# A change to a kernel

A Trainium2 kernel in raw Bass. Each change is traced through the code before it is run; then its result is given, and at the end why.

## The inputs

From the reference program:

~~~python
kernel_name = 'mk_flamingo_gated_d1_seqx_r8_b203c1'
~~~

The reference program's inputs, by name, type and shape:

~~~text
x: float32 [8, 128, 256]
ctx_2048: float32 [8, 128, 256]
g_xattn: float32 [1]
g_ffn: float32 [1]
L0_ffn_w1: float32 [1024, 256]
L0_ffn_b1: float32 [1024]
L0_ffn_w2: float32 [256, 1024]
L0_ffn_b2: float32 [256]
~~~

## The kernel

This version passes the check below.

~~~python
from contextlib import ExitStack
import concourse.bass as bass
from concourse import mybir
F32 = mybir.dt.float32
F32R = mybir.dt.float32r
BF16 = mybir.dt.bfloat16
ALU = mybir.AluOpType
ACT = mybir.ActivationFunctionType
P = 128
def flamingo_gated_block(
    nc: bass.Bass,
    x: bass.AP,
    ctx_kv: bass.AP,
    g_xattn: bass.AP,
    g_ffn: bass.AP,
    w1: bass.AP,
    b1: bass.AP,
    w2: bass.AP,
    b2: bass.AP,
    out: bass.AP,
):
    B, D, N = x.shape
    F = w1.shape[0]
    NC = N // P
    FC = F // P
    TOKENS = B * D
    PAIRS = B // 2
    HALF_W = FC // 2
    UNIT = 512
    GROUPS = [(0, 2), (2, 4), (4, 8)]
    units = []
    first_unit = []
    for a, b in GROUPS:
        first_unit.append(len(units))
        slots = UNIT // ((b - a) * D)
        units += [(a, b, range(j, j + slots)) for j in range(0, FC, slots)]
    NU = len(units)
    SM_SCALE = float(D) ** -0.5
    LN_EPS = 1e-5
    QUANT_EPS = 1e-8
    HALF_MEAN = 0.5 / (F * N)
    assert D == P and N == 2 * P and F % (2 * P) == 0 and all((b - a) * D <= UNIT for a, b in GROUPS)
    with ExitStack() as stack:
        def sb(name, shape, dt=F32):
            return stack.enter_context(nc.sbuf_tensor(name, shape, dt))
        def sem(name):
            return stack.enter_context(nc.semaphore(name))
        x_sb = sb("x_sb", [P, B, N])
        c_sb = sb("c_sb", [P, B, N])
        w1_sb = sb("w1_sb", [P, FC, N])
        w2_sb = sb("w2_sb", [P, NC, F])
        b1_sb = sb("b1_sb", [P, FC])
        b2_sb = sb("b2_sb", [P, N])
        gates = sb("gates", [P, 2])
        ident = sb("ident", [P, P])
        ident16 = sb("ident16", [P, P], BF16)
        ones = sb("ones", [P, P])
        neg_half = sb("neg_half", [P, B])
        stats1 = sb("stats1", [P, B, 6])
        mv1 = sb("mv1", [P, B, 2])
        var1 = sb("var1", [P, B])
        rstd1 = sb("rstd1", [P, B])
        q_sb = sb("q_sb", [P, B, N])
        ctxT = sb("ctxT", [P, B, NC, P])
        PR = 3
        probs = sb("probs", [P, PR, NC, N])
        tg = sb("tg", [P, 2])
        x1 = sb("x1", [P, B, N])
        stats2 = sb("stats2", [P, B, 6])
        mv2 = sb("mv2", [P, B, 2])
        var2 = sb("var2", [P, B])
        rstd2 = sb("rstd2", [P, B])
        z_sb = sb("z_sb", [P, B, N])
        zT_hi = sb("zT_hi", [P, NC, TOKENS], F32R)
        zT_lo = sb("zT_lo", [P, NC, TOKENS], F32R)
        w1_abs = sb("w1_abs", [P, F * N // P])
        row_abs = sb("row_abs", [P, 2, 2])
        thr = sb("thr", [P, 2])
        large = sb("large", [P, F * N // P], BF16)
        t1 = sb("t1", [P, FC, N], BF16)
        t2 = sb("t2", [P, NC, F], BF16)
        w_sign = sb("w_sign", [P, 2, F * N // P], BF16)
        w1T = sb("w1T", [P, FC, NC, P], F32R)
        w2T = sb("w2T", [P, FC, N], F32R)
        GR = 3
        act = sb("act", [P, GR, UNIT])
        act_hi = sb("act_hi", [P, NU, UNIT], F32R)
        act_lo = sb("act_lo", [P, NU, UNIT], F32R)
        b2g = sb("b2g", [P, N])
        x1b = x_sb
        out_sb = q_sb
        banks = [stack.enter_context(nc.psum_tensor(f"bank{i}", [P, 512], F32)) for i in range(8)]
        score_ps = [banks[0], banks[1]]
        pv_ps = [banks[2], banks[3]]
        tr_ps = [banks[4], banks[5]]
        z_ps = [banks[6], banks[7], banks[6], banks[4]]
        mean_ps = [banks[7], banks[6]]
        wt_ps = [banks[4], banks[5], banks[5], banks[4]]
        h_ps = [banks[0], banks[1], banks[2], banks[3]]
        NH = len(h_ps)
        o_ps = [banks[6], banks[7]]
        x_loads = [(0, 1), (1, 2), (2, 4), (4, 8)]
        load_of = [next(i for i, (a, b) in enumerate(x_loads) if a <= n < b) for n in range(B)]
        x_in = [sem(f"x_in{i}") for i in range(len(x_loads))]
        c_in = [sem(f"c_in{i}") for i in range(len(x_loads))]
        w1_in, w2_in = sem("w1_in"), sem("w2_in")
        g1_in, g2_in, b1_in, b2_in = sem("g1_in"), sem("g2_in"), sem("b1_in"), sem("b2_in")
        ident_zero, ident_one, ident_ready, const_ready = (
            sem("ident_zero"), sem("ident_one"), sem("ident_ready"), sem("const_ready"))
        stats1_done, mv1_done, var1_done, rstd1_done, q_done = (
            sem("stats1_done"), sem("mv1_done"), sem("var1_done"), sem("rstd1_done"), sem("q_done"))
        ctx_tr, ctxT_done = sem("ctx_tr"), sem("ctxT_done")
        scores_done, probs_done, pv_done = sem("scores_done"), sem("probs_done"), sem("pv_done")
        tg_done, x1_done = sem("tg_done"), sem("x1_done")
        stats2_done, mv2_done, var2_done, rstd2_done, z_done = (
            sem("stats2_done"), sem("mv2_done"), sem("var2_done"), sem("rstd2_done"), sem("z_done"))
        z_tr, zhi_done, zlo_done = sem("z_tr"), sem("zhi_done"), sem("zlo_done")
        abs_done, mean_done, thr_done = sem("abs_done"), sem("mean_done"), sem("thr_done")
        sign_done, large_done, tern_done = sem("sign_done"), sem("large_done"), sem("tern_done")
        tern2_done = sem("tern2_done")
        hi2_done = sem("hi2_done")
        w_tr, wT_done = sem("w_tr"), sem("wT_done")
        h_done, act_done, hi_done, lo_done = sem("h_done"), sem("act_done"), sem("hi_done"), sem("lo_done")
        b2g_done, x1b_done, o_done, out_done, stored = (
            sem("b2g_done"), sem("x1b_done"), sem("o_done"), sem("out_done"), sem("stored"))
        x_dram = x.rearrange("b d n -> d b n")
        c_dram = ctx_kv.rearrange("b d n -> d b n")
        out_dram = out.rearrange("b d n -> d b n")
        w1_dram = w1.rearrange("(p j) n -> p j n", j=FC)
        b1_dram = b1.rearrange("(p j) -> p j", j=FC)
        w2_dram = w2.rearrange("(c p) f -> p c f", p=P)
        WCOLS = F * N // P
        w1_flat = w1_sb[:, :, :].rearrange("p j n -> p (j n)")
        w2_flat = w2_sb[:, :, :].rearrange("p c f -> p (c f)")
        t1_flat = t1[:, :, :].rearrange("p j n -> p (j n)")
        t2_flat = t2[:, :, :].rearrange("p c f -> p (c f)")
        HI_ON_VECTOR = [u for u in range(NU) if len(units[u][2]) > 1]
        hi_count = [sum(v not in HI_ON_VECTOR for v in range(u + 1)) for u in range(NU)]
        w_flat = [w1_flat, w2_flat]
        abs_flat = [w1_abs[:, :], w1_flat]
        block = stack.enter_context(nc.Block())
        @block.sync
        def _(sp):
            def load_batches(i):
                a, b = x_loads[i]
                sp.dma_start(x_sb[:, a:b, :], x_dram[:, a:b, :]).then_inc(x_in[i], 16)
                sp.dma_start(c_sb[:, a:b, :], c_dram[:, a:b, :]).then_inc(c_in[i], 16)
            load_batches(0)
            load_batches(1)
            load_batches(2)
            load_batches(3)
            sp.dma_start(w1_sb[:, :, :], w1_dram).then_inc(w1_in, 16)
            sp.dma_start(w2_sb[:, :, :], w2_dram).then_inc(w2_in, 16)
            sp.dma_start(b1_sb[:, :], b1_dram).then_inc(b1_in, 16)
            sp.dma_start(b2_sb[:, :], b2.partition_broadcast(P)).then_inc(b2_in, 16)
            for b in range(B):
                sp.wait_ge(out_done, b + 1)
                sp.dma_start(out_dram[:, b, :], out_sb[:, b, :]).then_inc(stored, 16)
            sp.wait_ge(stored, 16 * B)
        @block.gpsimd
        def _(pool):
            nc.gpsimd.memset(ident[:, :], 0.0).then_inc(ident_zero, 1)
            nc.gpsimd.memset(neg_half[:, :], -0.5).then_inc(const_ready, 1)
            pool.wait_ge(ident_zero, 1)
            nc.gpsimd.affine_select(out=ident[:, :], in_=ident[:, :], compare_op=ALU.not_equal, fill=1.0,
                                    base=0, pattern=[[-1, P]], channel_multiplier=1).then_inc(ident_one, 1)
            pool.dma_start(gates[:, 0:1], g_xattn.partition_broadcast(P)).then_inc(g1_in, 16)
            pool.dma_start(gates[:, 1:2], g_ffn.partition_broadcast(P)).then_inc(g2_in, 16)
            def rstd(mv, var, r, mv_sem, var_sem, r_sem, a, b):
                pool.wait_ge(mv_sem, b)
                nc.gpsimd.tensor_scalar(var[:, a:b], mv[:, a:b, 1], LN_EPS, None, ALU.add).then_inc(var_sem, b - a)
                pool.wait_ge(var_sem, b)
                pool.wait_ge(const_ready, 1)
                nc.gpsimd.tensor_tensor(r[:, a:b], var[:, a:b], neg_half[:, a:b], ALU.pow).then_inc(r_sem, b - a)
            for a, b in ((0, 1), (1, 2), (2, 4), (4, 8)):
                rstd(mv1, var1, rstd1, mv1_done, var1_done, rstd1_done, a, b)
            def ternary2(h):
                part = slice(h * WCOLS // 2, (h + 1) * WCOLS // 2)
                pool.wait_ge(large_done, 3 + h)
                pool.wait_ge(sign_done, 3 + h)
                nc.gpsimd.tensor_tensor(t2_flat[:, part], large[:, part], w_sign[:, 1, part],
                                        ALU.mult).then_inc(tern2_done, 1)
            for b in range(B):
                rstd(mv2, var2, rstd2, mv2_done, var2_done, rstd2_done, b, b + 1)
            ternary2(0)
            ternary2(1)
            pool.wait_ge(b2_in, 16)
            pool.wait_ge(tg_done, 1)
            nc.gpsimd.tensor_scalar(b2g[:, :], b2_sb[:, :], tg[:, 1:2], 1.0, ALU.mult, ALU.mult).then_inc(b2g_done, 1)
            pool.wait_ge(b2g_done, 1)
            for b in range(B):
                pool.wait_ge(x1_done, b + 1)
                nc.gpsimd.tensor_tensor(x1b[:, b, :], x1[:, b, :], b2g[:, :], ALU.add).then_inc(x1b_done, 1)
        @block.scalar
        def _(act_e):
            nc.scalar.preload_act_table(ACT.Sigmoid)
            def ctxT_copy(b):
                act_e.wait_ge(ctx_tr, b + 1)
                nc.scalar.activation(ctxT[:, b, :, :], tr_ps[b % 2][:, 0:N].rearrange("p (c v) -> p c v", c=NC),
                                     ACT.Copy).then_inc(ctxT_done, 1)
            def sigmoid(b):
                act_e.wait_ge(scores_done, b + 1)
                if b >= PR:
                    act_e.wait_ge(pv_done, b - PR + 1)
                nc.scalar.activation(probs[:, b % PR, :, :], score_ps[b % 2][:, :].rearrange("p (c m) -> p c m", c=NC),
                                     ACT.Sigmoid, scale=SM_SCALE).then_inc(probs_done, 1)
            def z_hi(k):
                act_e.wait_ge(z_tr, k + 1)
                nc.scalar.activation(
                    zT_hi[:, :, 2 * k * P:(2 * k + 2) * P].rearrange("p c (b t) -> p b c t", b=2),
                    z_ps[k][:, :].rearrange("p (b c t) -> p b c t", b=2, c=NC), ACT.Copy).then_inc(zhi_done, 1)
            def abs_sum(i, h):
                act_e.wait_ge((w1_in, w2_in)[i], 16)
                part = slice(h * WCOLS // 2, (h + 1) * WCOLS // 2)
                if i == 1:
                    act_e.wait_ge(sign_done, 2)
                nc.scalar.activation(abs_flat[i][:, part], w_flat[i][:, part], ACT.Abs,
                                     accum_out=row_abs[:, i, h:h + 1]).then_inc(abs_done, 1)
            def sign(i, h):
                part = slice(h * WCOLS // 2, (h + 1) * WCOLS // 2)
                nc.scalar.activation(w_sign[:, i, part], w_flat[i][:, part],
                                     ACT.Sign).then_inc(sign_done, 1)
            def wT_copy(dst, i):
                act_e.wait_ge(w_tr, i + 1)
                nc.scalar.activation(dst, wt_ps[i][:, :].bitcast(BF16), ACT.Copy).then_inc(wT_done, 1)
            def gelu(u):
                a, b, slots = units[u]
                n = (b - a) * D
                act_e.wait_ge(h_done, u + 1)
                if u == 0:
                    act_e.wait_ge(b1_in, 16)
                if u >= GR:
                    act_e.wait_ge(lo_done, u - GR + 1)
                for i, j in enumerate(slots):
                    op = nc.scalar.activation(act[:, u % GR, i * n:(i + 1) * n], h_ps[u % NH][:, i * n:(i + 1) * n],
                                              ACT.Gelu, bias=b1_sb[:, j:j + 1])
                op.then_inc(act_done, 1)
                if u not in HI_ON_VECTOR:
                    for i, j in enumerate(slots):
                        op = nc.scalar.activation(act_hi[:, u, i * n:(i + 1) * n], h_ps[u % NH][:, i * n:(i + 1) * n],
                                                  ACT.Gelu, bias=b1_sb[:, j:j + 1])
                    op.then_inc(hi_done, 1)
            for s in range(B):
                ctxT_copy(s)
                sigmoid(s)
                if s == 0:
                    act_e.wait_ge(g1_in, 16)
                    act_e.wait_ge(g2_in, 16)
                    nc.scalar.activation(tg[:, :], gates[:, :], ACT.Tanh).then_inc(tg_done, 1)
                if s in (2, 3):
                    abs_sum(0, s - 2)
                if s in (4, 5):
                    sign(0, s - 4)
                if s in (6, 7):
                    abs_sum(1, s - 6)
                if s == 5:
                    z_hi(0)
            wT_copy(w1T[:, 0:HALF_W, :, :].rearrange("p j c f -> p (j c f)"), 0)
            z_hi(1)
            wT_copy(w1T[:, HALF_W:FC, :, :].rearrange("p j c f -> p (j c f)"), 1)
            nc.scalar.preload_act_table(ACT.Gelu)
            sign(1, 0)
            gelu(0)
            sign(1, 1)
            for u in range(1, NU):
                gelu(u)
                if u == 2:
                    z_hi(2)
                if u == 4:
                    z_hi(3)
                if u in (4, 5):
                    h = u - 4
                    wT_copy(w2T[:, h * HALF_W:(h + 1) * HALF_W, :].rearrange("p j d -> p (j d)"), 2 + h)
        @block.vector
        def _(dve):
            nc.vector.memset(ones[:, :], 1.0).then_inc(const_ready, 1)
            dve.wait_ge(ident_one, 1)
            nc.vector.tensor_copy(ident16[:, :], ident[:, :]).then_inc(ident_ready, 1)
            def ln_stats(src, stats, mv, s_sem, mv_sem, b, between=None):
                nc.vector.bn_stats(stats[:, b, :], src[:, b, :]).then_inc(s_sem, 1)
                if between:
                    between()
                dve.wait_ge(s_sem, b + 1)
                nc.vector.bn_aggr(mv[:, b, :], stats[:, b, :]).then_inc(mv_sem, 1)
            def stats_x(b):
                dve.wait_ge(x_in[load_of[b]], 16)
                ln_stats(x_sb, stats1, mv1, stats1_done, mv1_done, b)
            def normed(dst, src, mv, r, r_sem, d_sem, b):
                dve.wait_ge(r_sem, b + 1)
                nc.vector.tensor_scalar(dst[:, b, :], src[:, b, :], mv[:, b, 0:1], r[:, b:b + 1],
                                        ALU.subtract, ALU.mult).then_inc(d_sem, 1)
            def q_of(b):
                normed(q_sb, x_sb, mv1, rstd1, rstd1_done, q_done, b)
            def residual1(b, before, between):
                if b >= 2:
                    z_of(b - 2)
                before()
                dve.wait_ge(pv_done, b + 1)
                dve.wait_ge(tg_done, 1)
                nc.vector.scalar_tensor_tensor(out=x1[:, b, :], in0=pv_ps[b % 2][:, 0:N], scalar=tg[:, 0:1],
                                               in1=x_sb[:, b, :], op0=ALU.mult, op1=ALU.add).then_inc(x1_done, 1)
                dve.wait_ge(x1_done, b + 1)
                ln_stats(x1, stats2, mv2, stats2_done, mv2_done, b, between)
            def z_of(b):
                normed(z_sb, x1, mv2, rstd2, rstd2_done, z_done, b)
            def z_lo(k):
                dve.wait_ge(zhi_done, k + 1)
                tokens = slice(2 * k * P, (2 * k + 2) * P)
                nc.vector.tensor_tensor(
                    zT_lo[:, :, tokens].rearrange("p c (b t) -> p b c t", b=2),
                    z_ps[k][:, :].rearrange("p (b c t) -> p b c t", b=2, c=NC),
                    zT_hi[:, :, tokens].bitcast(F32).rearrange("p c (b t) -> p b c t", b=2),
                    ALU.subtract).then_inc(zlo_done, 1)
            def threshold(i):
                dve.wait_ge(mean_done, i + 1)
                nc.vector.tensor_scalar(thr[:, i:i + 1], mean_ps[i][:, 0:1], HALF_MEAN, 0.5 * QUANT_EPS,
                                        ALU.mult, ALU.max).then_inc(thr_done, 1)
            def mask(i, h):
                part = slice(h * WCOLS // 2, (h + 1) * WCOLS // 2)
                dve.wait_ge(thr_done, i + 1)
                if i == 1:
                    dve.wait_ge(tern_done, h + 1)
                nc.vector.tensor_scalar(large[:, part], abs_flat[i][:, part], thr[:, i:i + 1], None,
                                        ALU.is_gt).then_inc(large_done, 1)
            def ternary1(h):
                part = slice(h * WCOLS // 2, (h + 1) * WCOLS // 2)
                dve.wait_ge(large_done, h + 1)
                dve.wait_ge(sign_done, h + 1)
                nc.vector.tensor_tensor(t1_flat[:, part], large[:, part], w_sign[:, 0, part],
                                        ALU.mult).then_inc(tern_done, 1)
            def act_rest(u):
                dve.wait_ge(act_done, u + 1)
                if u in HI_ON_VECTOR:
                    nc.vector.tensor_copy(act_hi[:, u, :], act[:, u % GR, :]).then_inc(hi2_done, 1)
                    dve.wait_ge(hi2_done, HI_ON_VECTOR.index(u) + 1)
                else:
                    dve.wait_ge(hi_done, hi_count[u])
                nc.vector.tensor_tensor(act_lo[:, u, :], act[:, u % GR, :], act_hi[:, u, :].bitcast(F32),
                                        ALU.subtract).then_inc(lo_done, 1)
            def residual2(b):
                dve.wait_ge(o_done, b + 1)
                dve.wait_ge(x1b_done, b + 1)
                nc.vector.scalar_tensor_tensor(out=out_sb[:, b, :], in0=o_ps[b % 2][:, 0:N], scalar=tg[:, 1:2],
                                               in1=x1b[:, b, :], op0=ALU.mult, op1=ALU.add).then_inc(out_done, 1)
            stats_x(0)
            stats_x(1)
            q_of(0)
            stats_x(2)
            q_of(1)
            stats_x(3)
            stats_x(4)
            q_of(2)
            q_of(3)
            for b in range(5, B):
                stats_x(b)
            for b in range(4, B):
                q_of(b)
            def before(b):
                if b == 3:
                    mask(0, 1)
                    ternary1(0)
                if b == 4:
                    ternary1(1)
            def between(b):
                if b == 2:
                    threshold(0)
                    mask(0, 0)
                if b == 5:
                    threshold(1)
                    mask(1, 0)
                if b in (4, 5):
                    z_lo(b - 4)
                if b == 6:
                    mask(1, 1)
            for b in range(B):
                residual1(b, lambda: before(b), lambda: between(b))
            z_of(B - 2)
            z_of(B - 1)
            for u in range(NU):
                act_rest(u)
                if u == 1:
                    z_lo(2)
                if u == 3:
                    z_lo(3)
                if u == 10:
                    residual2(0)
                if u == 13:
                    residual2(1)
            for b in range(2, B):
                residual2(b)
        @block.tensor
        def _(pe):
            def ctx_transposes(b):
                pe.wait_ge(c_in[load_of[b]], 16)
                if b >= 2:
                    pe.wait_ge(ctxT_done, b - 1)
                for c in range(NC):
                    mm = nc.tensor.transpose(tr_ps[b % 2][:, c * P:(c + 1) * P], c_sb[:, b, c * P:(c + 1) * P],
                                             ident[:, :])
                mm.then_inc(ctx_tr, 1)
            def scores(b):
                pe.wait_ge(q_done, b + 1)
                if b >= 2:
                    pe.wait_ge(probs_done, b - 1)
                for c in range(NC):
                    mm = nc.tensor.matmul(score_ps[b % 2][:, c * N:(c + 1) * N], q_sb[:, b, c * P:(c + 1) * P],
                                          c_sb[:, b, :], start=True, stop=True)
                mm.then_inc(scores_done, 1)
            def pv(b):
                pe.wait_ge(ctxT_done, b + 1)
                pe.wait_ge(probs_done, b + 1)
                if b >= 2:
                    pe.wait_ge(x1_done, b - 1)
                for c in range(NC):
                    mm = nc.tensor.matmul(pv_ps[b % 2][:, 0:N], ctxT[:, b, c, :], probs[:, b % PR, c, :],
                                          start=(c == 0), stop=(c == NC - 1))
                mm.then_inc(pv_done, 1)
            def z_transposes(k):
                pe.wait_ge(z_done, 2 * k + 2)
                if k == 1:
                    pe.wait_ge(thr_done, 1)
                if k == 2:
                    pe.wait_ge(thr_done, 2)
                if k == 3:
                    pe.wait_ge(wT_done, 1)
                for b in range(2):
                    for c in range(NC):
                        mm = nc.tensor.transpose(z_ps[k][:, (2 * b + c) * P:(2 * b + c + 1) * P],
                                                 z_sb[:, 2 * k + b, c * P:(c + 1) * P], ident[:, :])
                mm.then_inc(z_tr, 1)
            def mean(i):
                pe.wait_ge(abs_done, 2 * i + 2)
                pe.wait_ge(const_ready, 2)
                if i == 1:
                    pe.wait_ge(zlo_done, 1)
                for h in range(2):
                    mm = nc.tensor.matmul(mean_ps[i][:, 0:1], ones[:, :], row_abs[:, i, h:h + 1], start=(h == 0),
                                          stop=(h == 1))
                mm.then_inc(mean_done, 1)
            def w1_transposes(h):
                pe.wait_ge(tern_done, h + 1)
                pe.wait_ge(ctxT_done, B - 1 + h)
                for j in range(HALF_W):
                    for c in range(NC):
                        mm = nc.tensor.transpose(wt_ps[h][:, :].bitcast(BF16)[:, (j * NC + c) * P:(j * NC + c + 1) * P],
                                                 t1[:, h * HALF_W + j, c * P:(c + 1) * P], ident16[:, :])
                mm.then_inc(w_tr, 1)
            def w2_transposes(h):
                pe.wait_ge(tern2_done, 2)
                pe.wait_ge(wT_done, 2)
                if h == 1:
                    pe.wait_ge(zlo_done, 4)
                by_slot = t2[:, :, :].rearrange("p c (f j) -> p c j f", j=FC)
                for j in range(HALF_W):
                    for c in range(NC):
                        mm = nc.tensor.transpose(
                            wt_ps[2 + h][:, :].bitcast(BF16)[:, (j * NC + c) * P:(j * NC + c + 1) * P],
                            by_slot[:, c, h * HALF_W + j, :], ident16[:, :])
                mm.then_inc(w_tr, 1)
            def up(u):
                a, b, slots = units[u]
                n = (b - a) * D
                pe.wait_ge(zlo_done, b // 2)
                pe.wait_ge(wT_done, 1 + slots[-1] // HALF_W)
                if u >= NH:
                    pe.wait_ge(act_done, u - NH + 1)
                    if u - NH not in HI_ON_VECTOR:
                        pe.wait_ge(hi_done, hi_count[u - NH])
                elif u < 2:
                    pe.wait_ge(probs_done, B)
                else:
                    pe.wait_ge(x1_done, B + u - 3)
                for i, j in enumerate(slots):
                    for c in range(NC):
                        for k, part in enumerate((zT_hi, zT_lo)):
                            mm = nc.tensor.matmul(h_ps[u % NH][:, i * n:(i + 1) * n], w1T[:, j, c, :],
                                                  part[:, c, a * D:b * D],
                                                  start=(c == 0 and k == 0), stop=(c == NC - 1 and k == 1))
                mm.then_inc(h_done, 1)
            def down(b):
                g = next(i for i, (a, e) in enumerate(GROUPS) if a <= b < e)
                a, e = GROUPS[g]
                n = (e - a) * D
                last = first_unit[g + 1] if g + 1 < len(GROUPS) else NU
                pe.wait_ge(lo_done, last)
                if b == 0:
                    pe.wait_ge(wT_done, 4)
                    pe.wait_ge(zlo_done, 3)
                if b >= 2:
                    pe.wait_ge(out_done, b - 1)
                for j in range(FC):
                    u, i = divmod(j * n, UNIT)
                    at = i + (b - a) * D
                    for k, part in enumerate((act_hi, act_lo)):
                        mm = nc.tensor.matmul(o_ps[b % 2][:, 0:N], part[:, first_unit[g] + u, at:at + D], w2T[:, j, :],
                                              start=(j == 0 and k == 0), stop=(j == FC - 1 and k == 1))
                mm.then_inc(o_done, 1)
            pe.wait_ge(ident_one, 1)
            for s in range(B):
                ctx_transposes(s)
                scores(s)
                if s >= 2:
                    pv(s - 2)
                if s == 4:
                    mean(0)
                if s == 5:
                    z_transposes(0)
            pe.wait_ge(ident_ready, 1)
            w1_transposes(0)
            pv(B - 2)
            mean(1)
            w1_transposes(1)
            z_transposes(1)
            pv(B - 1)
            order = [("up", 0), ("up", 1), ("up", 2), ("z", 2), ("up", 3), ("up", 4), ("z", 3), ("up", 5), ("w2", 0),
                     ("w2", 1), ("up", 6), ("up", 7), ("down", 0), ("up", 8), ("up", 9), ("down", 1), ("up", 10),
                     ("up", 11), ("up", 12), ("down", 2), ("up", 13), ("up", 14), ("up", 15), ("down", 3), ("down", 4),
                     ("down", 5), ("down", 6), ("down", 7)]
            for what, i in order:
                {"up": up, "down": down, "z": z_transposes, "w2": w2_transposes}[what](i)
_INS = ["x", "ctx_2048", "g_xattn", "g_ffn", "L0_ffn_w1", "L0_ffn_b1", "L0_ffn_w2", "L0_ffn_b2"]
def kernel(**inputs):
    import numpy as np
    import concourse.bacc as bacc
    from concourse.bass_utils import run_bass_kernel_spmd
    nc = bacc.Bacc("TRN2", target_bir_lowering=False, num_devices=1)
    arrays, args = {}, []
    for name in _INS:
        a = np.ascontiguousarray(inputs[name])
        arrays[f"in_{name}"] = a
        args.append(nc.dram_tensor(f"in_{name}", a.shape, mybir.dt.from_np(a.dtype), kind="ExternalInput").ap())
    shape = inputs["x"].shape
    args.append(nc.dram_tensor("out_x", shape, F32, kind="ExternalOutput").ap())
    flamingo_gated_block(nc, *args)
    r = run_bass_kernel_spmd(nc, [arrays], core_ids=[0])
    return r.results[0]["out_x"]
~~~

## The check

Each version is built for the chip and then run in the instruction-level simulator with its race detector on. The run must end, and the outputs must be finite and agree with the reference within bounds. A version can fail by a data race, a semaphore race, a deadlock, NaN or inf, wrong values, a read of memory that it has not written, or a refusal by the build. The simulator fills memory that was never written with NaN and refuses most reads of bytes that still belong to an earlier tile. The race detector takes semaphore waits and drains, with what follows from them, as order. Queue order serves between TensorE's matmuls and transposes, except in the row-tile case below; on another engine it does not order a compute instruction's write after an earlier compute instruction's read, whatever the distance. It also counts as data races, when nothing orders them, two engines on one PSUM bank and 32-partition quadrant, reads included; two matmuls from different row tiles of one tiling mode into one bank and quadrant; and two Pool instructions in which different Q7 cores both read or both write the same 16 partitions, the cores being counted from each operand's start partition. A wait on an engine's compute instruction covers its earlier compute instructions. Most reads of SBUF or PSUM bytes last written under another tensor's name are refused, padding included.

## Change 1, to the kernel above

~~~diff
--- before.py
+++ after.py
@@ -27,6 +27,8 @@
     PAIRS = B // 2
     HALF_W = FC // 2
     UNIT = 512
+    Q_ON_POOL = 4
+    Z_ON_POOL = 6
     GROUPS = [(0, 2), (2, 4), (4, 8)]
     units = []
     first_unit = []
@@ -38,6 +40,7 @@
     SM_SCALE = float(D) ** -0.5
     LN_EPS = 1e-5
     QUANT_EPS = 1e-8
+    WARM_UPS = 8
     HALF_MEAN = 0.5 / (F * N)
     assert D == P and N == 2 * P and F % (2 * P) == 0 and all((b - a) * D <= UNIT for a, b in GROUPS)
     with ExitStack() as stack:
@@ -56,9 +59,11 @@
         ident16 = sb("ident16", [P, P], BF16)
         ones = sb("ones", [P, P])
         neg_half = sb("neg_half", [P, B])
+        warm = sb("warm", [P, UNIT], BF16)
         stats1 = sb("stats1", [P, B, 6])
         mv1 = sb("mv1", [P, B, 2])
         var1 = sb("var1", [P, B])
+        neg_mean1 = sb("neg_mean1", [P, B])
         rstd1 = sb("rstd1", [P, B])
         q_sb = sb("q_sb", [P, B, N])
         ctxT = sb("ctxT", [P, B, NC, P])
@@ -69,6 +74,7 @@
         stats2 = sb("stats2", [P, B, 6])
         mv2 = sb("mv2", [P, B, 2])
         var2 = sb("var2", [P, B])
+        neg_mean2 = sb("neg_mean2", [P, B])
         rstd2 = sb("rstd2", [P, B])
         z_sb = sb("z_sb", [P, B, N])
         zT_hi = sb("zT_hi", [P, NC, TOKENS], F32R)
@@ -105,8 +111,8 @@
         c_in = [sem(f"c_in{i}") for i in range(len(x_loads))]
         w1_in, w2_in = sem("w1_in"), sem("w2_in")
         g1_in, g2_in, b1_in, b2_in = sem("g1_in"), sem("g2_in"), sem("b1_in"), sem("b2_in")
-        ident_zero, ident_one, ident_ready, const_ready = (
-            sem("ident_zero"), sem("ident_one"), sem("ident_ready"), sem("const_ready"))
+        warm_zero, ident_zero, ident_one, ident_ready, const_ready = (
+            sem("warm_zero"), sem("ident_zero"), sem("ident_one"), sem("ident_ready"), sem("const_ready"))
         stats1_done, mv1_done, var1_done, rstd1_done, q_done = (
             sem("stats1_done"), sem("mv1_done"), sem("var1_done"), sem("rstd1_done"), sem("q_done"))
         ctx_tr, ctxT_done = sem("ctx_tr"), sem("ctxT_done")
@@ -114,10 +120,12 @@
         tg_done, x1_done = sem("tg_done"), sem("x1_done")
         stats2_done, mv2_done, var2_done, rstd2_done, z_done = (
             sem("stats2_done"), sem("mv2_done"), sem("var2_done"), sem("rstd2_done"), sem("z_done"))
+        neg1_done, neg2_done, q_pool, z_pool = sem("neg1_done"), sem("neg2_done"), sem("q_pool"), sem("z_pool")
         z_tr, zhi_done, zlo_done = sem("z_tr"), sem("zhi_done"), sem("zlo_done")
         abs_done, mean_done, thr_done = sem("abs_done"), sem("mean_done"), sem("thr_done")
         sign_done, large_done, tern_done = sem("sign_done"), sem("large_done"), sem("tern_done")
         tern2_done = sem("tern2_done")
+        tern2v_done = sem("tern2v_done")
         hi2_done = sem("hi2_done")
         w_tr, wT_done = sem("w_tr"), sem("wT_done")
         h_done, act_done, hi_done, lo_done = sem("h_done"), sem("act_done"), sem("hi_done"), sem("lo_done")
@@ -172,18 +180,30 @@
                 pool.wait_ge(var_sem, b)
                 pool.wait_ge(const_ready, 1)
                 nc.gpsimd.tensor_tensor(r[:, a:b], var[:, a:b], neg_half[:, a:b], ALU.pow).then_inc(r_sem, b - a)
-            for a, b in ((0, 1), (1, 2), (2, 4), (4, 8)):
-                rstd(mv1, var1, rstd1, mv1_done, var1_done, rstd1_done, a, b)
+            def normed(dst, src, mv, neg_mean, r, neg_sem, r_sem, d_sem, a, b):
+                nc.gpsimd.tensor_scalar(neg_mean[:, a:b], mv[:, a:b, 0], -1.0, 1.0, ALU.mult,
+                                        ALU.mult).then_inc(neg_sem, b - a)
+                pool.wait_ge(r_sem, b)
+                for n in range(a, b):
+                    pool.wait_ge(neg_sem, b - Q_ON_POOL if neg_sem is neg1_done else b)
+                    nc.gpsimd.tensor_scalar(dst[:, n, :], src[:, n, :], neg_mean[:, n:n + 1], r[:, n:n + 1],
+                                            ALU.add, ALU.mult).then_inc(d_sem, 1)
             def ternary2(h):
                 part = slice(h * WCOLS // 2, (h + 1) * WCOLS // 2)
                 pool.wait_ge(large_done, 3 + h)
                 pool.wait_ge(sign_done, 3 + h)
                 nc.gpsimd.tensor_tensor(t2_flat[:, part], large[:, part], w_sign[:, 1, part],
                                         ALU.mult).then_inc(tern2_done, 1)
-            for b in range(B):
+            for a, b in ((0, 1), (1, 2), (2, 4), (4, 8)):
+                rstd(mv1, var1, rstd1, mv1_done, var1_done, rstd1_done, a, b)
+            normed(q_sb, x_sb, mv1, neg_mean1, rstd1, neg1_done, rstd1_done, q_pool, Q_ON_POOL, B)
+            for b in range(Z_ON_POOL):
                 rstd(mv2, var2, rstd2, mv2_done, var2_done, rstd2_done, b, b + 1)
-            ternary2(0)
-            ternary2(1)
+                normed(z_sb, x1, mv2, neg_mean2, rstd2, neg2_done, rstd2_done, z_pool, b, b + 1)
+            for b in range(Z_ON_POOL, B):
+                if b == B - 1:
+                    ternary2(0)
+                rstd(mv2, var2, rstd2, mv2_done, var2_done, rstd2_done, b, b + 1)
             pool.wait_ge(b2_in, 16)
             pool.wait_ge(tg_done, 1)
             nc.gpsimd.tensor_scalar(b2g[:, :], b2_sb[:, :], tg[:, 1:2], 1.0, ALU.mult, ALU.mult).then_inc(b2g_done, 1)
@@ -247,32 +267,35 @@
                     act_e.wait_ge(g1_in, 16)
                     act_e.wait_ge(g2_in, 16)
                     nc.scalar.activation(tg[:, :], gates[:, :], ACT.Tanh).then_inc(tg_done, 1)
-                if s in (2, 3):
-                    abs_sum(0, s - 2)
-                if s in (4, 5):
-                    sign(0, s - 4)
+                if s in (3,):
+                    abs_sum(0, 0)
+                    abs_sum(0, 1)
+                if s == 4:
+                    sign(0, 0)
+                if s == 5:
+                    sign(0, 1)
+                    z_hi(0)
                 if s in (6, 7):
                     abs_sum(1, s - 6)
-                if s == 5:
-                    z_hi(0)
+            sign(1, 0)
             wT_copy(w1T[:, 0:HALF_W, :, :].rearrange("p j c f -> p (j c f)"), 0)
             z_hi(1)
             wT_copy(w1T[:, HALF_W:FC, :, :].rearrange("p j c f -> p (j c f)"), 1)
             nc.scalar.preload_act_table(ACT.Gelu)
-            sign(1, 0)
+            sign(1, 1)
             gelu(0)
-            sign(1, 1)
             for u in range(1, NU):
                 gelu(u)
-                if u == 2:
+                if u == 3:
                     z_hi(2)
                 if u == 4:
                     z_hi(3)
-                if u in (4, 5):
-                    h = u - 4
+                if u == 3:
+                  for h in (0, 1):
                     wT_copy(w2T[:, h * HALF_W:(h + 1) * HALF_W, :].rearrange("p j d -> p (j d)"), 2 + h)
         @block.vector
         def _(dve):
+            nc.vector.memset(warm[:, :], 0.0).then_inc(warm_zero, 1)
             nc.vector.memset(ones[:, :], 1.0).then_inc(const_ready, 1)
             dve.wait_ge(ident_one, 1)
             nc.vector.tensor_copy(ident16[:, :], ident[:, :]).then_inc(ident_ready, 1)
@@ -292,8 +315,6 @@
             def q_of(b):
                 normed(q_sb, x_sb, mv1, rstd1, rstd1_done, q_done, b)
             def residual1(b, before, between):
-                if b >= 2:
-                    z_of(b - 2)
                 before()
                 dve.wait_ge(pv_done, b + 1)
                 dve.wait_ge(tg_done, 1)
@@ -328,6 +349,12 @@
                 dve.wait_ge(sign_done, h + 1)
                 nc.vector.tensor_tensor(t1_flat[:, part], large[:, part], w_sign[:, 0, part],
                                         ALU.mult).then_inc(tern_done, 1)
+            def ternary2(h):
+                part = slice(h * WCOLS // 2, (h + 1) * WCOLS // 2)
+                dve.wait_ge(large_done, 3 + h)
+                dve.wait_ge(sign_done, 3 + h)
+                nc.vector.tensor_tensor(t2_flat[:, part], large[:, part], w_sign[:, 1, part],
+                                        ALU.mult).then_inc(tern2v_done, 1)
             def act_rest(u):
                 dve.wait_ge(act_done, u + 1)
                 if u in HI_ON_VECTOR:
@@ -353,8 +380,6 @@
             q_of(3)
             for b in range(5, B):
                 stats_x(b)
-            for b in range(4, B):
-                q_of(b)
             def before(b):
                 if b == 3:
                     mask(0, 1)
@@ -367,26 +392,30 @@
                     mask(0, 0)
                 if b == 5:
                     threshold(1)
-                    mask(1, 0)
-                if b in (4, 5):
-                    z_lo(b - 4)
-                if b == 6:
-                    mask(1, 1)
+                if b in (6, 7):
+                    mask(1, b - 6)
+                if b == 4:
+                    z_lo(0)
+                if b == 7:
+                    z_lo(1)
             for b in range(B):
                 residual1(b, lambda: before(b), lambda: between(b))
-            z_of(B - 2)
-            z_of(B - 1)
+            for b in range(Z_ON_POOL, B):
+                z_of(b)
             for u in range(NU):
                 act_rest(u)
-                if u == 1:
+                if u == 0:
+                    ternary2(1)
+                if u == 3:
                     z_lo(2)
-                if u == 3:
+                if u == 4:
+                    residual2(0)
                     z_lo(3)
-                if u == 10:
-                    residual2(0)
-                if u == 13:
+                if u == 7:
                     residual2(1)
-            for b in range(2, B):
+                if u == 11:
+                    residual2(2)
+            for b in range(3, B):
                 residual2(b)
         @block.tensor
         def _(pe):
@@ -399,7 +428,10 @@
                                              ident[:, :])
                 mm.then_inc(ctx_tr, 1)
             def scores(b):
-                pe.wait_ge(q_done, b + 1)
+                if b < Q_ON_POOL:
+                    pe.wait_ge(q_done, b + 1)
+                else:
+                    pe.wait_ge(q_pool, b + 1 - Q_ON_POOL)
                 if b >= 2:
                     pe.wait_ge(probs_done, b - 1)
                 for c in range(NC):
@@ -416,7 +448,10 @@
                                           start=(c == 0), stop=(c == NC - 1))
                 mm.then_inc(pv_done, 1)
             def z_transposes(k):
-                pe.wait_ge(z_done, 2 * k + 2)
+                if 2 * k < Z_ON_POOL:
+                    pe.wait_ge(z_pool, 2 * k + 2)
+                else:
+                    pe.wait_ge(z_done, 2 * k + 2 - Z_ON_POOL)
                 if k == 1:
                     pe.wait_ge(thr_done, 1)
                 if k == 2:
@@ -446,7 +481,8 @@
                                                  t1[:, h * HALF_W + j, c * P:(c + 1) * P], ident16[:, :])
                 mm.then_inc(w_tr, 1)
             def w2_transposes(h):
-                pe.wait_ge(tern2_done, 2)
+                pe.wait_ge(tern2_done, 1)
+                pe.wait_ge(tern2v_done, 1)
                 pe.wait_ge(wT_done, 2)
                 if h == 1:
                     pe.wait_ge(zlo_done, 4)
@@ -495,6 +531,9 @@
                         mm = nc.tensor.matmul(o_ps[b % 2][:, 0:N], part[:, first_unit[g] + u, at:at + D], w2T[:, j, :],
                                               start=(j == 0 and k == 0), stop=(j == FC - 1 and k == 1))
                 mm.then_inc(o_done, 1)
+            pe.wait_ge(warm_zero, 1)
+            for _ in range(WARM_UPS):
+                nc.tensor.matmul(o_ps[1][:, :], warm[:, 0:P], warm[:, :], start=True, stop=True)
             pe.wait_ge(ident_one, 1)
             for s in range(B):
                 ctx_transposes(s)
@@ -512,12 +551,24 @@
             w1_transposes(1)
             z_transposes(1)
             pv(B - 1)
-            order = [("up", 0), ("up", 1), ("up", 2), ("z", 2), ("up", 3), ("up", 4), ("z", 3), ("up", 5), ("w2", 0),
-                     ("w2", 1), ("up", 6), ("up", 7), ("down", 0), ("up", 8), ("up", 9), ("down", 1), ("up", 10),
-                     ("up", 11), ("up", 12), ("down", 2), ("up", 13), ("up", 14), ("up", 15), ("down", 3), ("down", 4),
-                     ("down", 5), ("down", 6), ("down", 7)]
-            for what, i in order:
-                {"up": up, "down": down, "z": z_transposes, "w2": w2_transposes}[what](i)
+            for u in range(4):
+                up(u)
+            z_transposes(2)
+            w2_transposes(0)
+            w2_transposes(1)
+            up(4)
+            down(0)
+            z_transposes(3)
+            for u in range(5, 8):
+                up(u)
+            down(1)
+            for u in range(8, 12):
+                up(u)
+            down(2)
+            for u in range(12, NU):
+                up(u)
+            for b in range(3, B):
+                down(b)
 _INS = ["x", "ctx_2048", "g_xattn", "g_ffn", "L0_ffn_w1", "L0_ffn_b1", "L0_ffn_w2", "L0_ffn_b2"]
 def kernel(**inputs):
     import numpy as np
~~~

### Trace

1. Hunks in order:
- Constants `Q_ON_POOL = 4`, `Z_ON_POOL = 6`, `WARM_UPS = 8`.
- New SBUF buffers `warm` (bf16), `neg_mean1`, `neg_mean2`.
- New semaphores `warm_zero`, `neg1_done`, `neg2_done`, `q_pool`, `z_pool`, `tern2v_done`.
- Pool gains `normed` for q 4..7 and z 0..5, and keeps only `ternary2(0)`, placed before `rstd` 7.
- Scalar: `abs_sum(0, *)` both at s = 3, `sign(0, *)` at 4 and 5, `sign(1, 0)` after the loop, `sign(1, 1)` before `gelu(0)`, `z_hi(2)` and both w2 copies at u = 3, `z_hi(3)` at u = 4.
- Vector: memset of `warm`; q 4..7 and z 0..5 removed; `ternary2(1)` added; `mask(1, *)`, `z_lo` and `residual2` moved.
- Tensor: waits on `q_pool` and `z_pool`, w2 waits on `tern2_done` 1 and `tern2v_done` 1, warm-up matmuls into bank 7, and a new tail order.

2. Constants. With B = 8 and N = 256, the passing order ends at unit 15, so NU = 16. The groups give FC/2 + FC/2 + FC units, hence FC = 8, HALF_W = 4 and WCOLS = 2048. `HI_ON_VECTOR` is units 0..7 and `first_unit` is [0, 4, 8].

3. Warm-ups. `memset(warm)` increments `warm_zero`, and PE waits for 1. Operands are bf16 [128,128] and [128,512]; the output is 512 fp32, one full bank. Does the garbage in bank 7 reach `mean_ps[0]`, also bank 7? `mean(0)` is later on PE and has `start=(h == 0)`, so it overwrites. No other engine touches bank 7 before `threshold(0)`, which waits on `mean_done`. Closed.

4. q on Pool. `rstd` for (4, 8) waits `mv1_done` 8, which orders the x loads and the statistics. The `neg_mean1[:, 4:8]` write adds 4 to `neg1_done`; the wait is `b - Q_ON_POOL` = 4. `rstd1_done` reaches 8 before the reads. Four writes bring `q_pool` to 4. `scores(4)` waits for 1 and `scores(7)` for 4. These are SBUF operands, legal on Pool.
   Could Pool's later write of `x1b`, which is `x_sb`, overtake its own read for q? For b = 4 it waits `x1_done` 5. That follows `pv(4)`, hence `scores(4)`, which waited `q_pool` 1, so the read is complete. For b = 7 the same chain uses `q_pool` 4. Closed.

5. `const_ready`. Pool's wait for 1 can be met by the `ones` memset rather than `neg_half`. It comes after the `mv1_done` wait, and Vector reached that point only after `ident_one`, whose Pool instruction follows the `neg_half` memset. Both increments are complete by then. Closed.

6. z on Pool. For b = 0, `mv2_done` 1, `rstd2_done` 1 and `neg2_done` 1 precede the z write; for b = 5 the three values are 6. x1 is ordered through `mv2_done`. `z_transposes(0)`, (1), (2) wait `z_pool` 2, 4, 6. Vector writes z 6 and 7 after `rstd2_done` 7 and 8, giving `z_done` 2. `z_transposes(3)` waits 8 - 6 = 2. The counts agree.

7. Can the attention phase stall?
- `threshold(0)` in between(2) needs `mean(0)` at PE s = 4, which needs `abs_done` 2 from Scalar s = 3 and `pv(2)` with `x1_done` 1.
- `ternary1(0)` in before(3) needs `sign_done` 1 from Scalar s = 4. That needs `scores(4)` and `pv_done` 2, not x1 of batch 3.
- `ternary1(1)` needs `sign_done` 2 at s = 5, issued ahead of `z_hi(0)`.
- `z_hi(0)` needs `z_transposes(0)`, reached after `pv(3)` with `x1_done` 2.
- `threshold(1)` in between(5) needs `mean(1)`, after `pv(6)` with `x1_done` 5, plus `zlo_done` 1 from between(4). Scalar supplies `abs_done` 4 at s = 7.
- `z_lo(1)` in between(7) needs `z_transposes(1)`, which precedes `pv(7)`.

   All of these close.

8. Split of `ternary2`. Pool waits `large_done` 3, from `mask(1, 0)` in between(6), and `sign_done` 3, from `sign(1, 0)`. Neither depends on `rstd` 7. Vector's half waits 4 and 4; `sign(1, 1)` precedes `gelu(0)`, and `act_rest(0)` has already waited for that gelu. The halves of `t2` correspond to c = 0 and c = 1, and the w2 transposes wait for one increment from each writer. Both halves are ordered.

9. First units of the tail. `up(0)` needs `zlo_done` 1, `wT_done` 1 and `probs_done` 8. `up(2)` needs `wT_done` 2 and `x1_done` 7, and `up(3)` needs `x1_done` 8. All are met. `z_transposes(2)` writes bank 6 after `thr_done` 2 and `z_pool` 6, bringing `z_tr` to 3. `w2_transposes(0)` writes bank 5 after `wT_done` 2, and `w_tr` becomes 3.

10. `w2_transposes(1)` keeps `if h == 1: pe.wait_ge(zlo_done, 4)`, because `wt_ps[3]` and `z_ps[3]` are both bank 4. Who supplies the fourth increment? `z_lo(k)` increments once per k, so it must be `z_lo(3)`. That waits `zhi_done` 4, from `z_hi(3)`, which waits `z_tr` 4. `z_tr` is incremented only once per `z_transposes`, so the fourth comes from `z_transposes(3)`.
   The new PE order is `z_transposes(2)`, `w2_transposes(0)`, `w2_transposes(1)`, `up(4)`, `down(0)`, `z_transposes(3)`. The old list had ("z", 3) before ("w2", 1). PE now sits at a wait whose increment depends on a later instruction in its own stream. The Trainium skill's TensorE page lets only LDWEIGHTS move ahead of running matmuls; matmuls stay in program order. Nothing carries `z_transposes(3)` over the wait.

11. State at the stop. Vector completes `act_rest(3)` and `z_lo(2)`, so `zlo_done` is 3, then waits for `act_done` 5. Scalar passes `z_hi(2)` and the copy for `w_tr` 3, then waits for `w_tr` 4, short of `gelu(4)`. PE waits for `zlo_done` 4. Pool can finish x1b, but supplies none of these. SP waits for `out_done` 1. The cycle does not depend on timing.

12. Remaining places. `z_transposes(3)` waits only `wT_done` 1 for bank 4. Placed after `w2_transposes(1)`, it would not by itself wait for the Scalar copy of that bank, but `down(0)` just before it waits `wT_done` 4. `down(0)` needs `lo_done` 4, available from the first four units. `residual2(0)` at u = 4 precedes `z_lo(3)`, and, apart from the `zlo_done` 4 wait of step 10, its `o_done` 1 does not depend on z 3. None of this is reached.

13. Weighing. The moved q and z work, the split ternary and the warm-ups are ordered by their waits up to the stop. The one certain fault is the `zlo_done` 4 wait ahead of `z_transposes(3)`, met on every schedule before any output is stored. The forecast is a deadlock.

Verdict before the run: it deadlocks (chance of passing: 2 in 100).

### Result

The version deadlocked.

~~~text
DeadlockException: Deadlock detected!
simulate(): machine quiescent with 24 timeline(s) still parked — deadlock:
  core 0 I-1053: parked on SemWait { wait: SyncWait { sync_type: semaphore, id: 96, ant_name: Some("barrier_Pool_Activation_PE_DVE_SP_gather"), wait_mode: sem_ge_imm, wait_value: Some(4), wait_reg: None }, receive_overhead_ns: 8 }
  core 0 I-293: parked on SemWait { wait: SyncWait { sync_type: semaphore, id: 152, ant_name: Some("w_tr"), wait_mode: sem_ge_imm, wait_value: Some(4), wait_reg: None }, receive_overhead_ns: 8 }
  core 0 I-496: parked on SemWait { wait: SyncWait { sync_type: semaphore, id: 155, ant_name: Some("act_done"), wait_mode: sem_ge_imm, wait_value: Some(5), wait_reg: None }, receive_overhead_ns: 7 }
  core 0 I-65: parked on SemWait { wait: SyncWait { sync_type: semaphore, id: 161, ant_name: Some("out_done"), wait_mode: sem_ge_imm, wait_value: Some(1), wait_reg: None }, receive_overhead_ns: 0 }
  core 0 I-777: parked on SemWait { wait: SyncWait { sync_type: semaphore, id: 142, ant_name: Some("zlo_done"), wait_mode: sem_ge_imm, wait_value: Some(4), wait_reg: None }, receive_overhead_ns: 29 }
[cut]
~~~

## Trying a fix

Steps 10 and 11 found this: I-777, parked on `zlo_done` 4, is `w2_transposes(1)`, ahead of `z_transposes(3)`; `w_tr` 4, `act_done` 5 and `out_done` 1 follow. The printed message is cut. With bank 4's users swapped, the later one must wait for `wT_done` 4.

~~~diff
--- before.py
+++ after.py
@@ -458,5 +458,5 @@
                     pe.wait_ge(thr_done, 2)
                 if k == 3:
-                    pe.wait_ge(wT_done, 1)
+                    pe.wait_ge(wT_done, 4)
                 for b in range(2):
                     for c in range(NC):
@@ -485,6 +485,4 @@
                 pe.wait_ge(tern2v_done, 1)
                 pe.wait_ge(wT_done, 2)
-                if h == 1:
-                    pe.wait_ge(zlo_done, 4)
                 by_slot = t2[:, :, :].rearrange("p c (f j) -> p c j f", j=FC)
                 for j in range(HALF_W):
~~~

`wT_done` 2 covers the last read of bank 4 before `w2_transposes(1)`. Scalar issues both w2 copies before `gelu(4)`, so `wT_done` 4 needs nothing from z 3; `z_transposes(3)` then releases `z_hi(3)`, `z_lo(3)` and `up(8)`. The later `down` and `residual2` waits also find earlier suppliers. The remaining risk is a race in the unreached tail or in the work moved to Pool; the counts leave that unlikely. Chance of passing: 90 in 100.

The patched version passed the check.

The patched version passed, so the cycle is cured and nothing later stopped it; it was not run on a chip. The PE order is kept and no overlap given up. "The later one must wait for `wT_done` 4" holds of bank 4, but `down(0)` already waits for that count before `z_transposes(3)`. The raised wait adds no order here and was not tested alone. Moving `z_transposes(3)` back ahead of `w2_transposes(1)` and keeping the `zlo_done` 4 wait would not do alone: Scalar issues `z_hi(3)` only after the copy that waits for `w_tr` 4, so a cycle would remain.

## Why change 1 failed

The deciding rule is that a wait must not stand ahead of its only supplier in one engine's stream. It comes from the code and is borne out by the run. A chip would hang too: the Trainium skill's debugging page lists unsatisfiable semaphore waits as a cause of hangs, and its TensorE page keeps matmuls in program order. Before the change, `("z", 3)` stood before `("w2", 1)`.

The trace in hindsight. Step 10 decided it, and step 11 placed the stop on the right waits. The deadlock settles only that the run got as far as that wait. The order that step 12 gives for bank 4, `down(0)` with its `wT_done` 4 before `z_transposes(3)`, was reached in the patched version, which passed with the same PE order. Step 12 named no second fault, and none showed.

To carry over. When a change reorders calls on one engine, follow each wait inside a moved call back through the other engines to its last increment, and check that this increment does not depend on a call now placed later on the same engine. If the wait guards a shared PSUM bank, see which bank and copy-out wait replace it.
